# A change to a kernel

A Trainium2 kernel in raw Bass. Each change is traced through the code before it is run; then its result is given, and at the end why.

## The inputs

The reference program's inputs, by name, type and shape:

~~~text
L0_attn_x: float32 [8, 512, 128]
L0_attn_wq: float32 [128, 128]
L0_attn_wk: float32 [128, 128]
L0_attn_wv: float32 [128, 128]
L0_attn_wo: float32 [128, 128]
L0_ffn_Wg: float32 [8, 128]
L0_ffn_W1: float32 [8, 352, 128]
L0_ffn_W2: float32 [8, 128, 352]
L0_ffn_W3: float32 [8, 352, 128]
L1_attn_Wq: float32 [128, 128]
L1_attn_Wk: float32 [128, 128]
L1_attn_Wv: float32 [128, 128]
L1_attn_lambda_params: float32 [4]
L1_attn_g1: float32 [128]
L1_attn_g2: float32 [8]
L1_attn_g3: float32 [128]
L1_attn_W1: float32 [128, 128]
L1_attn_W2: float32 [128, 128]
L1_ffn_router_w: float32 [160, 128]
L1_ffn_expert_bias: float32 [160]
L1_ffn_w_gate: float32 [160, 64, 128]
L1_ffn_w_down: float32 [160, 128, 64]
L1_ffn_w_gate_shared: float32 [64, 128]
L1_ffn_w_down_shared: float32 [128, 64]
~~~

## The kernel

This version passes the check below. Parts that the changes do not touch are left out, as marked.

~~~python
import concourse.bass as bass
from concourse import mybir
from contextlib import ExitStack
import numpy as np
F32 = mybir.dt.float32
BF16 = mybir.dt.bfloat16
I32, U32 = mybir.dt.int32, mybir.dt.uint32
ALU = mybir.AluOpType
ACT = mybir.ActivationFunctionType
AX = mybir.AxisListType
P = 128
D = 128
NB = 8
L = 512
T = L // P
H = 16
HD = D // H
HA = HD + 1
E0, HID0 = 8, 352
U0 = E0 * HID0 // P
E1, INTER = 160, 64
TOPK1 = 8
LAG = 2
RH = 3
TILES = E1 + NB * L * TOPK1 // P
Q = 4
GROUPS = 2 * -(-TILES // (2 * Q * NB))
NG = GROUPS * NB
NJ = NG * Q
JB = -(-NJ // P)
LN_EPS = 1e-5
ATT_EPS = 1e-6
RMS_EPS = float(np.finfo(np.float32).eps)
LAMBDA_INIT = 0.8 - 0.6 * float(np.exp(-0.3 * 0))
SCALE1 = 1.0 / float(np.sqrt(D // 2))
PER_BATCH = dict(
# ... lines 37 to 56 left out
LINKS = dict(dve_link=105, dve_link2=41, dve_link3=42)
class Seen:
    def __init__(self, sems):
        self.sems, self.count, self.reg, self.first = sems, {n: 0 for n in sems}, None, 0
        self.readers = {}
    def value(self, name, count):
        if self.reg is None:
            return count
        return (self.reg - self.first) * self.sems[name][1] + count
    def next(self, name, by=1):
        self.count[name] += by
        for names in self.readers.values():
            if name in names:
                names.remove(name)
        return self.sems[name][0], self.value(name, self.count[name])
    def lag(self, name, by):
        c = self.count[name] + 1 - by
        return None if c <= 0 and self.reg is None else (self.sems[name][0], self.value(name, c))
    def bank(self, bank):
        return [self.next(n) for n in list(self.readers.pop(bank, []))]
    def loop(self, reg, first):
        self.reg, self.first, self.entry = reg, first, dict(self.count)
    def loop_end(self, trips):
        for n, (_, per) in self.sems.items():
            got = self.count[n] - self.entry[n]
            assert got in (0, per), f"{n}: {got} events in the loop's body, {per} declared"
            self.count[n] += got * (trips - 1)
        self.reg = None
STEPS = {0: ["res_silu"], 1: ["res_gate"], 2: ["res_T"], 3: ["res_norm"], 6: ["xn1_T"], 7: ["xn1T_copy"],
         8: ["router1"], 9: ["probs1"], 10: ["topk1"], 14: ["rank"], 15: ["place"], 40: ["scatter"],
         18: ["norm0"], 21: ["xn0_T"], 22: ["xn0T_copy"], 23: ["router0"], 24: ["exp0"], 25: ["topk0"], 29: ["cw0_T"],
         30: ["cw0T_copy"], 83: ["wo"], 84: ["s0"]}
for t in range(T):
    for at, name in ((0, "qkv0"), (1, "rope"), (3, "qk_T"), (4, "qkT_copy"), (5, "scores_a"), (6, "mask_a"),
                     (8, "scores_b"), (9, "mask_b"), (10, "av"), (11, "o_norm"), (12, "o_T"), (12, "oT_copy")):
        STEPS.setdefault(31 + 13 * t + at, []).append((name, t))
RES = {"res_silu", "res_gate", "res_T", "res_norm", "xn1_T", "xn1T_copy", "router1", "probs1", "topk1", "rank", "place",
       "scatter"}
STEPS1 = {1: ["xg", "shared_up"], 2: ["shared_down"]}
for t in range(T):
    for at, name in ((1, "qkv1"), (1, "elu1"), (2, "mix1"), (3, "a1_T")):
        STEPS1.setdefault(3 * t + at, []).append((name, t))
STEPS1[12] += ["a1T_copy", "ffh1", "gelu1"]
STEPS1[13] = ["ffo1", "s1"]
def beside(table, u, want):
    for s in table.get(u, []):
        name, t = s if isinstance(s, tuple) else (s, 0)
        if ("res" if name in RES else "pre") in want:
            yield name, t
def build(nc, a, out):
    ctx = ExitStack()
    with ctx:
        def sb(name, shape, dt=F32):
            return ctx.enter_context(nc.sbuf_tensor(name, shape, dt))
        def dram(name, shape, dt=F32):
            return nc.dram_tensor(name, shape, dt, kind="Internal").ap()
        w1_0, w3_0 = sb("w1_0", [P, U0 * P]), sb("w3_0", [P, U0 * P])
        w2_0 = sb("w2_0", [P, U0, D])
        wg_1 = sb("wg_1", [P, E1 * INTER])
        wd_1 = sb("wd_1", [P, E1 // 2 * D])
# ... lines 117 to 121 left out
        before, onesb = sb("before", [P, P], BF16), sb("onesb", [P, P], BF16)
# ... lines 123 to 136 left out
        dn, rc, o0, oT = sb("dn", [P, H]), sb("rc", [P, H]), sb("o0", [P, H, HD]), sb("oT", [P, L])
# ... lines 138 to 140 left out
        xr, x1n, xn1, xn1Tn = sb("xr", [P, T, D]), sb("x1n", [P, T, D]), sb("xn1", [P, T, D]), sb("xn1Tn", [P, L])
# ... lines 142 to 166 left out
        a1b, a1T, gl, s1b, sg, shb = xn1, oT, sT0, x1n, pT, xr
        idxc = idx
        xg = w1_0[:, 0:2 * Q * D].rearrange("p (r q d) -> p r q d", r=2, q=Q)
# ... lines 170 to 175 left out
        rows = dram("rows", (NJ * P, D))
        y_d = dram("y_rows", (NG * Q * P, D))
        tab_d = dram("tile_table", (2, JB * P), I32)
        x1_d, s1_d, sh_d = dram("x1_d", (NB, P, T, D)), dram("s1_d", (NB, P, T, D)), dram("sh_d", (NB, P, T, D))
        xn1T_d, pp_d = dram("xn1T_d", (NB, P, L)), dram("pp_d", (NB, P, 2, T, E1))
        ps = {n: ctx.enter_context(nc.psum_tensor(n, [P, 512], F32)) for n in ("G0", "G1", "B", "V", "ACC", "U", "X0", "X1")}
        G, B, V = [ps["G0"], ps["G1"]], ps["B"], ps["V"]
        ACC, U, X0, X1 = ps["ACC"], ps["U"], ps["X0"], ps["X1"]
        sems = {n: (ctx.enter_context(nc.semaphore(n)), LINKS.get(n, per)) for n, per in PER_BATCH.items()}
        sem = {n: s for n, (s, _) in sems.items()}
        loaded = {n: ctx.enter_context(nc.semaphore(f"{n}_loaded")) for n in ("small", "f0", "w1", "zeros", "tab")}
        once = {n: ctx.enter_context(nc.semaphore(n)) for n in ("const_ready", "zero_ready", "coef_in", "coef_exp", "half_in", "half_ps",
# ... lines 188 to 194 left out
        block = ctx.enter_context(nc.Block())
        def layer0(seen, fori, f0):
            f0(-1, False, {"pre"})
            f0(0, True, {"pre"})
            f0(1, True, {"res", "pre"})
            f0(2, True, {"res", "pre"})
            with fori(3, NB - 1) as g:
                seen.loop(g, 3)
                f0(g, True, {"res", "pre"})
                seen.loop_end(NB - 4)
            f0(NB - 1, True, {"res"})
            f0(NB, False, {"res"})
        def per_batch(seen, fori, f, first=0):
            f(0)
            with fori(1, NB) as b:
                seen.loop(b, 1)
                f(b)
                seen.loop_end(NB - 1)
        def done(eng, name, n):
            if not (isinstance(n, int) and n < 0):
                eng.wait_ge(sem[name], n + 1)
        def settled(eng, seen, name, by=1):
            if seen.count[name]:
                eng.wait_ge(sem[name], seen.value(name, seen.count[name]))
            seen.next(name, by)
        @block.sync
        def _(sp):
            seen = Seen(sems)
            def load(dst, src, name):
                sp.dma_start(dst, src).then_inc(sem[name], 16)
            load(xs[:], x_v[0], "x_loaded")
            load(xr[:], x_v[0], "xr_loaded")
            for t, n in small:
                sp.dma_start(t[:], a[n]).then_inc(loaded["small"], 16)
            for t, n in ((w1_0, "w1_0"), (w3_0, "w3_0"), (w2_0, "w2_0")):
                sp.dma_start(t[:], a[n]).then_inc(loaded["f0"], 16)
            sp.wait_ge(once["zero_ready"], 1)
            sp.dma_start(rows.rearrange("(p j r) d -> p j (r d)", p=P, r=T), oT[:].unsqueeze(1).broadcast_to([P, NJ // T, L]))\
                .then_inc(loaded["zeros"], 16)
            for t, n in ((wg_1, "wg_1"), (wd_1, "wd_1"), (wgs, "wgs"), (wds, "wds")):
                sp.dma_start(t[:], a[n]).then_inc(loaded["w1"], 16)
            def f0(b, units, want, more_x=True):
                if "res" in want:
                    sp.wait_ge(*seen.next("x1_ready"))
                    load(x1_d[b - 1], x1n[:], "x1_stored")
                    if not (isinstance(b, int) and b >= NB):
                        load(xr[:], x_v[b], "xr_loaded")
                if "pre" in want:
                    sp.wait_ge(*seen.next("xn0_ready"))
                    if more_x:
                        load(xs[:], x_v[b + 2], "x_loaded")
                if "res" in want:
                    sp.wait_ge(*seen.next("xn1T_ready"))
                    load(xn1T_d[b - 1], xn1Tn[:], "xn1T_stored")
                    sp.wait_ge(*seen.next("places_ready"))
                    load(pp_d[b - 1], pp[:], "pp_stored")
# ... lines 251 to 260 left out
            f0(NB, False, {"res"})
            sp.wait_ge(once["tab_ready"], 1)
            sp.dma_start(tab_d.rearrange("f (k p) -> p f k", p=P), tabi[:], allow_slow_non_contiguous=True).then_inc(once["tab_out"], 16)
            sp.wait_ge(once["tab_out"], 16)
            sp.dma_start(tabs, tab_d.rearrange("f (o j) -> o f j", o=1)).then_inc(loaded["tab"], 16)
            sp.wait_ge(loaded["tab"], 16)
            sp.wait_ge(sem["scattered"], 16 * T * TOPK1 * NB)
            sp.wait_ge(loaded["zeros"], 16)
            sp.wait_ge(sem["x1_stored"], 16 * NB)
            sp.wait_ge(sem["xn1T_stored"], 16 * NB)
            sp.wait_ge(sem["pp_stored"], 16 * NB)
            rows_v = rows.rearrange("(g q p) d -> g p q d", q=Q, p=P)
            def load_rows(n, par):
                done(sp, "xt_ps", n - 2)
                load(xg[:, par, :, :], rows_v[n], f"rows{par}_loaded")
            y_v = y_d.rearrange("(g q p) d -> g p q d", q=Q, p=P)
            def store_y(n, par):
                done(sp, "y_ready", n)
                sp.dma_start(y_v[n], ys[:, par, :].rearrange("p (q d) -> p q d", q=Q)).then_inc(once[f"yst{par}"], 16)
            LAGY = 5
            def layer1(b):
                for u in range(GROUPS):
                    n = b * GROUPS + u
                    if u == 1:
                        settled(sp, seen, "xg_ready")
                        settled(sp, seen, "sg_ps")
                        load(xin[:], xn1T_d[b], "xin_loaded")
                    load_rows(n, u % 2)
                    if not (isinstance(b, int) and n < LAGY):
                        store_y(n - LAGY, (u - LAGY) % 2)
                    if u == 6:
                        sp.wait_ge(*seen.next("sh_ready"))
                        load(sh_d[b], shb[:], "sh_stored")
                sp.wait_ge(*seen.next("s1_ready"))
                load(s1_d[b], s1b[:], "s1_stored")
            per_batch(seen, sp.Fori, layer1)
            for n in range(NG - LAGY, NG):
                store_y(n, n % 2)
            sp.wait_ge(sem["s1_stored"], 16 * NB)
            sp.wait_ge(sem["sh_stored"], 16 * NB)
            def end(b):
                load(pp[:], pp_d[b], "ppf_loaded")
                load(x1f[:], x1_d[b], "x1f_loaded")
                load(s1f[:], s1_d[b], "s1f_loaded")
                load(shf[:], sh_d[b], "shf_loaded")
                sp.wait_ge(*seen.next("out_ready"))
                load(out_v[b], outs[:], "out_stored")
            per_batch(seen, sp.Fori, end)
            sp.wait_ge(sem["out_stored"], 16 * NB)
        @block.tensor
        def _(pe):
            seen = Seen(sems)
            def reuse(bank):
                for s, v in seen.bank(bank):
                    pe.wait_ge(s, v)
            def transposes(bank, src, name):
                for t in range(T):
                    last = nc.tensor.transpose(ps[bank][:, t * P:(t + 1) * P], src(t), ident[:])
                last.then_inc(sem[name], 1)
            def s_xn0_T(t):
                pe.wait_ge(*seen.next("xn0_ready"))
                reuse("X0")
                transposes("X0", lambda t: xn0[:, t, :], "xn0T_ps")
                seen.readers["X0"] = ["xn0T_ready"]
            def s_router0(t):
                pe.wait_ge(*seen.next("xn0T_ready"))
                reuse("X1")
                for t in range(T):
                    last = nc.tensor.matmul(X1[:, t * E0:(t + 1) * E0], xn0Tn[:, t * P:(t + 1) * P], wr0[:], start=True, stop=True)
                last.then_inc(sem["lg0_ps"], 1)
                seen.readers["X1"] = ["e0_in"]
            def s_cw0_T(t):
                pe.wait_ge(*seen.next("cw0_ready"))
                reuse("X1")
                xb = X1[:, :].bitcast(BF16)
                for t in range(T):
                    last = nc.tensor.transpose(xb[0:3 * E0, t * P:(t + 1) * P],
                                               cwp0[:, t, :, :].rearrange("p a e -> p (a e)"), identb[:])
                last.then_inc(sem["cw0T_ps"], 1)
                seen.readers["X1"] = ["cw0T_ready"]
            def s_qkv0(t):
                reuse("X0")
                nc.tensor.matmul(X0[:, 0:3 * D], xn0Tn[:, t * P:(t + 1) * P], wqkv0[:], start=True, stop=True)\
                    .then_inc(sem["qkv0_ps"], 1)
                seen.readers["X0"] = ["rope_ready", "v0_ready"]
            def s_qk_T(t):
                pe.wait_ge(*seen.next("qk0_ready"))
                reuse("X1")
                nc.tensor.transpose(X1[:, 0:P], qk[:, 0:D], ident[:])
                nc.tensor.transpose(X1[:, P:2 * P], qk[:, D:2 * D], ident[:]).then_inc(sem["qkT0_ps"], 1)
                seen.readers["X1"] = ["qkT0_ready", "qm_ready"]
            def score(g, bank):
                reuse(bank)
                nc.tensor.matmul(ps[bank][:, :], qkT[32 * g:32 * g + 32, P:2 * P], qm[32 * g:32 * g + 32, :, :],
                                 start=True, stop=True).then_inc(sem["sc_ps"], 1)
                seen.readers[bank] = ["at_ready"]
# ... lines 357 to 365 left out
            def s_scores_b(t):
                pe.wait_ge(*seen.next("at_ready"))
                score_now(2, "X0")
                pe.wait_ge(*seen.next("at_ready"))
                score_now(3, "X1")
            def score_now(g, bank):
                nc.tensor.matmul(ps[bank][:, :], qkT[32 * g:32 * g + 32, P:2 * P], qm[32 * g:32 * g + 32, :, :],
                                 start=True, stop=True).then_inc(sem["sc_ps"], 1)
                seen.readers[bank] = []
# ... lines 375 to 385 left out
            def s_o_T(t):
                pe.wait_ge(*seen.next("o0_ready"))
                reuse("X1")
                nc.tensor.transpose(X1[:, 0:P], o0[:].rearrange("p h m -> p (h m)"), ident[:]).then_inc(sem["oT_ps"], 1)
                seen.readers["X1"] = ["oT_ready"]
            def s_wo(t):
                pe.wait_ge(*seen.next("oT_ready"))
                reuse("X0")
                nc.tensor.matmul(X0[:, :], wo0[:], oT[:], start=True, stop=True).then_inc(sem["sT0_ps"], 1)
                seen.readers["X0"] = ["sT0_ready"]
            def s_res_T(t):
                pe.wait_ge(*seen.next("pT0_ready"))
                reuse("X0")
                transposes("X0", lambda t: pT[:, t * P:(t + 1) * P], "p0_ps")
                seen.readers["X0"] = ["x1_ready"]
            def s_xn1_T(t):
                pe.wait_ge(*seen.next("xn1_ready"))
                reuse("X1")
                transposes("X1", lambda t: xn1[:, t, :], "xn1T_ps")
                seen.readers["X1"] = ["xn1T_ready"]
# ... lines 406 to 428 left out
            def s_qkv1(t):
                reuse("X0")
                nc.tensor.matmul(X0[:, 0:3 * D], xgT[:, t * P:(t + 1) * P], wqkv1[:], start=True, stop=True)\
                    .then_inc(sem["qkv1_ps"], 1)
                seen.readers["X0"] = ["mn1_ready", "mx1_ready", "v1_ready"]
            def s_a1_T(t):
                pe.wait_ge(*seen.next("a1_ready"))
                if t == 0:
                    reuse("X1")
                nc.tensor.transpose(X1[:, t * P:(t + 1) * P], a1b[:, t, :], ident[:]).then_inc(sem["a1T_ps"], 1)
                seen.readers["X1"] = ["a1T_ready"] if t == T - 1 else []
            def s_xg(t):
                pe.wait_ge(*seen.next("xg_ready"))
            def s_shared_up(t):
                reuse("U")
                nc.tensor.matmul(U[0:INTER, :], wgs[:], xin[:], start=True, stop=True).then_inc(sem["sg_ps"], 1)
                seen.readers["U"] = ["sg_ready"]
            def s_shared_down(t):
                pe.wait_ge(*seen.next("sg_ready"))
                reuse("X1")
                for t in range(T):
                    last = nc.tensor.matmul(X1[:, t * P:(t + 1) * P], sg[0:INTER, t * P:(t + 1) * P], wds[:], start=True, stop=True)
                last.then_inc(sem["sh_ps"], 1)
                seen.readers["X1"] = ["sh_ready"]
            def s_ffh1(t):
                pe.wait_ge(*seen.next("a1T_ready"))
                reuse("U")
                nc.tensor.matmul(U[:, :], wf1[:], a1T[:], start=True, stop=True).then_inc(sem["h1_ps"], 1)
                seen.readers["U"] = ["gl_ready"]
            def s_ffo1(t):
                pe.wait_ge(*seen.next("gl_ready"))
                reuse("X0")
                for t in range(T):
                    last = nc.tensor.matmul(X0[:, t * P:(t + 1) * P], gl[:, t * P:(t + 1) * P], wf2[:], start=True, stop=True)
                last.then_inc(sem["o1_ps"], 1)
                seen.readers["X0"] = ["s1_ready"]
            steps = {n[2:]: f for n, f in locals().items() if n.startswith("s_")}
            def others(table, u, want):
                for name, t in beside(table, u, want):
                    if name in steps:
                        steps[name](t)
            def f0(b, units, want):
                if units:
                    pe.wait_ge(*seen.next("rot_ready"))
                for s in range(4 * (U0 + LAG)):
                    u, part = divmod(s, 4)
                    if units and u < U0 and part == 0:
                        free = seen.lag("g_ps", 2)
                        if free:
                            pe.wait_ge(sem["silu_ready"], free[1])
                        nc.tensor.matmul(G[u % 2][:, :], w1_0[:, u * P:(u + 1) * P], xn0T[:], start=True, stop=True).then_inc(sem["g_ps"], 1)
                        seen.next("g_ps")
                    if units and u < U0 and part == 1:
                        free = seen.lag("up_ps", 1)
                        if free:
                            pe.wait_ge(sem["hu_ready"], free[1])
                        nc.tensor.matmul(U[:, :], w3_0[:, u * P:(u + 1) * P], xn0T[:], start=True, stop=True).then_inc(sem["up_ps"], 1)
                        seen.next("up_ps")
                    if units and u < U0 and part == 2:
                        free = seen.lag("b_ps", 1)
                        if free:
                            pe.wait_ge(sem["hw_ready"], free[1])
                        nc.tensor.matmul(B[:, :], sel0[:, u * P:(u + 1) * P], cw0T[:], start=True, stop=True).then_inc(sem["b_ps"], 1)
                        seen.next("b_ps")
                    if units and u >= LAG and part == 3:
                        v = u - LAG
                        if v == 0:
                            reuse("ACC")
                        pe.wait_ge(*seen.next("hw_ready"))
                        nc.tensor.matmul(ACC[:, :], w2_0[:, v, :], hw[:, v % RH, :], start=(v == 0), stop=(v == U0 - 1))\
                            .then_inc(sem["acc_done" if v == U0 - 1 else "down_done"], 1)
                    others(STEPS, s, want)
                if units:
                    seen.readers["ACC"] = ["gT0_ready"]
            pe.wait_ge(loaded["small"], 16 * len(small))
            pe.wait_ge(once["const_ready"], 1)
            pe.wait_ge(loaded["f0"], 48)
            layer0(seen, pe.Fori, f0)
            pe.wait_ge(once["half_in"], 1)
            for bank in ("X0", "X1", "V"):
                reuse(bank)
            for k in range(JB):
                last = nc.tensor.matmul(X0[:, k * P:(k + 1) * P], parj[:, k:k + 1].broadcast_to([P, P]), ident[:], start=True, stop=True)
            last.then_inc(once["half_ps"], 1)
            pe.wait_ge(once["half_ready"], 1)
            pe.wait_ge(loaded["w1"], 64)
            pe.wait_ge(loaded["tab"], 16)
            pe.wait_ge(once["phase2"], 1)
            def columns(field, n, high):
                _, at = nc.values_load_multi_w_load_instructions(
                    tabs[0:1, field, bass.ds(n * Q, Q)], engines=[mybir.EngineType.PE], min_val=0, max_val=high,
                    skip_runtime_bounds_check_because="the table's experts are held below E1")
                return at
            def group(n, b, u, stages):
                def has(k):
                    return k in stages and not (isinstance(b, int) and b == 0 and u < k)
                if has(0):
                    pe.wait_ge(sem[f"rows{u % 2}_loaded"], (b * (GROUPS // 2) + u // 2 + 1) * 16)
                    done(pe, "xt_ready", n - 1)
                    for q in range(Q):
                        last = nc.tensor.transpose(G[0][:, q * P:(q + 1) * P], xg[:, u % 2, q, :], ident[:])
                    last.then_inc(sem["xt_ps"], 1)
                if has(1):
                    done(pe, "xt_ready", n - 1)
                    done(pe, "gt_ready", n - 2)
                    at = columns(0, n - 1, (E1 - 1) * INTER)
                    for q in range(Q):
                        last = nc.tensor.matmul(B[:, q * INTER:(q + 1) * INTER], xgTt[:, q * P:(q + 1) * P],
                                                wg_1[:, bass.ds(at[q], INTER)], start=True, stop=True)
                    last.then_inc(sem["gt_ps"], 1)
                if has(2):
                    done(pe, "gt_ready", n - 2)
                    done(pe, "ht_ready", n - 3)
                    for q in range(Q):
                        last = nc.tensor.transpose(V[:, q * P:(q + 1) * P], h1d[:, q, :, :].rearrange("p a i -> p (a i)"), ident[:])
                    last.then_inc(sem["ht_ps"], 1)
                if has(3):
                    done(pe, "ht_ready", n - 3)
                    done(pe, "y_ready", n - 4)
                    at = columns(1, n - 3, (E1 // 2 - 1) * D)
                    for q in range(Q):
                        last = nc.tensor.matmul(ACC[:, q * P:(q + 1) * P], hT[:, q * P:(q + 1) * P],
                                                wd_1[:, bass.ds(at[q], D)], start=True, stop=True)
                    last.then_inc(sem["y_ps"], 1)
            def layer1(b):
                for u in range(GROUPS):
                    group(b * GROUPS + u, b, u, {0, 1, 2, 3})
                    others(STEPS1, u, {"pre"})
            per_batch(seen, pe.Fori, layer1)
            for k in range(1, 4):
                group(NG - 1 + k, NB, 10 ** 6, set(range(k, 4)))
        @block.scalar
        def _(act):
            seen = Seen(sems)
            def copy(dst, src, after, name):
                if after:
                    act.wait_ge(*seen.next(after))
                nc.scalar.activation(dst, src, ACT.Copy).then_inc(sem[name], 1)
            def s_xn0T_copy(t):
                settled(act, seen, "rot_ready")
                copy(xn0Tn[:], X0[:, :], "xn0T_ps", "xn0T_ready")
            def s_exp0(t):
                act.wait_ge(*seen.next("e0_in"))
                nc.scalar.activation(e0[:], l0[:], ACT.Exp).then_inc(sem["e0_ready"], 1)
            def s_cw0T_copy(t):
                copy(cw0Tn[:], X1[:, :].bitcast(BF16)[0:3 * E0, 0:L], "cw0T_ps", "cw0T_ready")
            def s_rope(t):
                act.wait_ge(*seen.next("rope_ready"))
                nc.scalar.activation(qk[:], rr[:], ACT.Relu).then_inc(sem["qk0_ready"], 1)
                copy(vaug[:, :, 0:HD], X0[:, 2 * D:3 * D].rearrange("p (h m) -> p h m", h=H), None, "v0_ready")
            def s_qkT_copy(t):
                copy(qkT[:], X1[:, 0:2 * P], "qkT0_ps", "qkT0_ready")
            def s_oT_copy(t):
                copy(oT[:, t * P:(t + 1) * P], X1[:, 0:P], "oT_ps", "oT_ready")
            def s_s0(t):
                settled(act, seen, "s_rot_ready")
                copy(sT0n[:], X0[:, :], "sT0_ps", "sT0_ready")
            def s_res_silu(t):
                act.wait_ge(*seen.next("acc_done"))
                nc.scalar.activation(gT[:], ACC[:, :], ACT.Silu).then_inc(sem["gT0_ready"], 1)
            def s_xn1T_copy(t):
                settled(act, seen, "xn1T_stored", 16)
                copy(xn1Tn[:], X1[:, :], "xn1T_ps", "xn1T_ready")
            def s_probs1(t):
                act.wait_ge(*seen.next("lg1a_ready"))
                act.wait_ge(*seen.next("lg1b_ready"))
                nc.scalar.activation(pr, place, ACT.Sigmoid).then_inc(sem["probs_ready"], 1)
            def s_elu1(t):
                act.wait_ge(*seen.next("mx1_ready"))
                nc.scalar.activation(v1[:], X0[:, 2 * D:3 * D], ACT.Copy, scale=r1c[:, t:t + 1]).then_inc(sem["v1_ready"], 1)
                act.wait_ge(*seen.next("mn1_ready"))
                nc.scalar.activation(ex1[:], mn1[:], ACT.Exp).then_inc(sem["ex1_ready"], 1)
            def s_shared_up(t):
                act.wait_ge(*seen.next("sg_ps"))
                nc.scalar.activation(sg[0:INTER, :], U[0:INTER, :], ACT.Silu).then_inc(sem["sg_ready"], 1)
            def s_shared_down(t):
                act.wait_ge(*seen.next("sh_ps"))
                settled(act, seen, "sh_stored", 16)
                nc.scalar.activation(shb[:], X1[:, :].rearrange("p (t d) -> p t d", t=T), ACT.Copy).then_inc(sem["sh_ready"], 1)
            def s_a1T_copy(t):
                act.wait_ge(*seen.next("a1T_ps", T))
                nc.scalar.activation(a1T[:], X1[:, :], ACT.Copy).then_inc(sem["a1T_ready"], 1)
            def s_gelu1(t):
                act.wait_ge(*seen.next("h1_ps"))
                nc.scalar.activation(gl[:], U[:, :], ACT.Gelu).then_inc(sem["gl_ready"], 1)
            steps = {n[2:]: f for n, f in locals().items() if n.startswith("s_")}
            def others(table, u, want):
                for name, t in beside(table, u, want):
                    if name in steps:
                        steps[name](t)
            def f0(b, units, want):
                for s in range(4 * U0):
                    u, part = divmod(s, 4)
                    if units and part == (1 if s > 4 else 1):
                        act.wait_ge(*seen.next("g_ps"))
                        if u >= 2:
                            act.wait_ge(*seen.next("hw_ready"))
                        nc.scalar.activation(hs[:, u % 2, :], G[u % 2][:, :], ACT.Silu).then_inc(sem["silu_ready"], 1)
                    others(STEPS, s, want)
                if units:
                    seen.next("hw_ready", 2)
            act.wait_ge(once["coef_in"], 2)
            nc.scalar.activation(lw[:, 2:4], lw[:, 0:2], ACT.Exp).then_inc(once["coef_exp"], 1)
            layer0(seen, act.Fori, f0)
            def group(n, b, u, stages):
                def has(k):
                    return k in stages and not (isinstance(b, int) and b == 0 and u < k)
                if has(0):
                    done(act, "xt_ps", n)
                    done(act, "gt_ps", n - 1)
                    nc.scalar.activation(xgTt[:], G[0][:, :], ACT.Copy).then_inc(sem["xt_ready"], 1)
                if has(1):
                    done(act, "gt_ps", n - 1)
                    done(act, "ht_ps", n - 2)
                    nc.scalar.activation(h1d[:], B[:, 0:Q * INTER].rearrange("p (q i) -> p q i", q=Q).unsqueeze(2)
                                         .broadcast_to([P, Q, 2, INTER]), ACT.Silu).then_inc(sem["gt_ready"], 1)
                if has(3):
                    done(act, "y_ps", n - 3)
                    par = (u - 3) % 2 if u < 10 ** 6 else (n - 3) % 2
                    if not (isinstance(b, int) and b == 0 and u < 5):
                        k = (b * (GROUPS // 2) + (u - 3) // 2) if u < 10 ** 6 else (n - 3) // 2
                        act.wait_ge(once[f"yst{par}"], k * 16)
                    nc.scalar.activation(ys[:, par, :], ACC[:, :], ACT.Copy).then_inc(sem["y_ready"], 1)
            def layer1(b):
                for u in range(GROUPS):
                    group(b * GROUPS + u, b, u, {0, 1, 3})
                    others(STEPS1, u, {"pre"})
            act.wait_ge(once["phase2"], 1)
            per_batch(seen, act.Fori, layer1)
            for k in range(1, 4):
                group(NG - 1 + k, NB, 10 ** 6, {1, 3} if k == 1 else {3})
            def end(b):
                act.wait_ge(*seen.next("sum_ready"))
                nc.scalar.activation(g1[:], acc[:].rearrange("p t d -> p (t d)"), ACT.Silu).then_inc(sem["g1_ready"], 1)
            per_batch(seen, act.Fori, end)
        @block.gpsimd
        def _(pool):
            seen = Seen(sems)
            def rsqrt(v, name="rsq"):
                pool.wait_ge(*seen.next(name + "_in"))
                nc.gpsimd.tensor_tensor(v, v, neg_half[:, 0:v.shape[1]], ALU.pow).then_inc(sem[name + "_ready"], 1)
            def waited(name):
                if seen.count[name]:
                    pool.wait_ge(sem[name], seen.value(name, seen.count[name]))
                seen.next(name)
                nc.gpsimd.tensor_tensor(ppause[:], neg_half[:, 0:1], neg_half[:, 0:1], ALU.mult).then_inc(sem[name], 1)
            def s_norm0(t):
                rsqrt(rs[:])
            def s_res_norm(t):
                rsqrt(rs[:])
                rsqrt(r1[:])
            def s_scatter(t):
                pool.wait_ge(*seen.next("idx_ready"))
                waited("pool_link")
                for t in range(T):
                    for k in range(TOPK1):
                        pool.indirect_dma_start(rows, bass.IndirectOffsetOnAxis(ap=idx[:, t * 8 + k:t * 8 + k + 1], axis=0), xn1[:, t, :], None)\
                            .then_inc(sem["scattered"], 16)
            def s_mix1(t):
                pool.wait_ge(*seen.next("k1_ready"))
                pool.wait_ge(*seen.next("v1_ready"))
                k = qk1[:, D:2 * D].rearrange("p (h e) -> p e h", h=H).unsqueeze(2).broadcast_to([P, HD, HD, H])
                v = v1[:].rearrange("p (h d) -> p d h", h=H).unsqueeze(1).broadcast_to([P, HD, HD, H])
                nc.gpsimd.tensor_tensor(prodA, k, v, ALU.mult).then_inc(sem["prod1_ready"], 1)
                rsqrt(ss1[:], "rsq1")
                rsqrt(rd1[:], "rsq1")
            steps = {n[2:]: f for n, f in locals().items() if n.startswith("s_")}
            def others(n, table, want):
                for u in range(n):
                    for name, t in beside(table, u, want):
                        if name in steps:
                            steps[name](t)
            nc.gpsimd.memset(oT[:], 0.0).then_inc(once["zero_ready"], 1)
            nc.gpsimd.memset(neg_half[:], -0.5).then_inc(once["neg_ready"], 1)
            pool.wait_ge(once["neg_ready"], 1)
            pool.wait_ge(loaded["zeros"], 16)
            layer0(seen, pool.Fori, lambda b, un, w: others(4 * U0, STEPS, w))
            pool.wait_ge(once["phase2"], 1)
            per_batch(seen, pool.Fori, lambda b: others(GROUPS, STEPS1, {"pre"}))
            for par in range(2):
                pool.wait_ge(once[f"yst{par}"], 16 * NG // 2)
            def end(b):
                for t in range(T):
                    if t == 0:
                        pool.wait_ge(*seen.next("idxc_ready"))
                    c = seen.count["gathered_used"] - 1
                    if c > 0 or seen.reg is not None:
                        pool.wait_ge(sem["gathered_used"], seen.value("gathered_used", c))
                    seen.next("gathered_used")
                    waited("pool_link3")
                    for k in range(TOPK1):
                        pool.indirect_dma_start(y8[:, t % 2, k, :], None, y_d, bass.IndirectOffsetOnAxis(ap=idxc[:, t * 8 + k:t * 8 + k + 1], axis=0))\
                            .then_inc(sem[f"gath{t % 2}"], 16)
            per_batch(seen, pool.Fori, end)
        @block.vector
        def _(dve):
            seen = Seen(sems)
            LK = ["dve_link"]
            def link(ins):
                seen.next(LK[0])
                ins.then_inc(sem[LK[0]], 1)
                return ins
            def join():
                dve.wait_ge(sem[LK[0]], seen.value(LK[0], seen.count[LK[0]]))
            def join_alone():
                join()
                nc.vector.memset(pause[:], 0.0)
            def rsqrt(ins, name="rsq"):
                ins.then_inc(sem[name + "_in"], 1)
                dve.wait_ge(*seen.next(name + "_ready"))
# ... lines 739 to 749 left out
            def parts(cw, rest, out_p, name):
                link(nc.vector.tensor_copy(out_p(0), cw))
                join()
                link(nc.vector.tensor_tensor(rest, cw, out_p(0), ALU.subtract))
                join()
                link(nc.vector.tensor_copy(out_p(1), rest))
                join()
                nc.vector.tensor_tensor(out_p(2), rest, out_p(1), ALU.subtract).then_inc(sem[name], 1)
            def s_norm0(t):
                dve.wait_ge(*seen.next("x_loaded", 16))
                norm(xs, xn0, "xn0_ready")
            def s_exp0(t):
                dve.wait_ge(*seen.next("lg0_ps"))
                lgt = X1[:, 0:T * E0].rearrange("p (t e) -> p t e", t=T)
                link(nc.vector.tensor_reduce(mx0[:], lgt, AX.X, ALU.max))
                join()
                nc.vector.tensor_tensor(l0[:], lgt, mx0[:].unsqueeze(2).broadcast_to([P, T, E0]), ALU.subtract).then_inc(sem["e0_in"], 1)
            def s_topk0(t):
                dve.wait_ge(*seen.next("e0_ready"))
# ... lines 769 to 803 left out
            def s_qkT_copy(t):
                dve.wait_ge(*seen.next("qkT0_ready"))
                nc.vector.tensor_tensor(qm[:], qkT[:, 0:P].unsqueeze(1).broadcast_to([P, 4, P]),
                                        headm[:].unsqueeze(2).broadcast_to([P, 4, P]), ALU.mult).then_inc(sem["qm_ready"], 1)
            def mask(g):
                dve.wait_ge(*seen.next("sc_ps"))
                nc.vector.tensor_tensor(att[:, g, :].rearrange("p (r i) -> p r i", r=4),
                                        (X0, X1)[g % 2][:, :].rearrange("p (r i) -> p r i", r=4),
                                        causal[:].unsqueeze(1).broadcast_to([P, 4, P]), ALU.mult).then_inc(sem["at_ready"], 1)
            def s_mask_a(t):
                mask(0)
                mask(1)
            def s_mask_b(t):
                mask(2)
                mask(3)
# ... lines 819 to 835 left out
            def s_res_gate(t):
                dve.wait_ge(*seen.next("gT0_ready"))
                dve.wait_ge(*seen.next("s_rot_ready"))
                nc.vector.tensor_tensor(pT[:], sT0[:], gT[:], ALU.mult).then_inc(sem["pT0_ready"], 1)
            def s_res_norm(t):
                dve.wait_ge(*seen.next("p0_ps"))
                dve.wait_ge(*seen.next("xr_loaded", 16))
                settled(dve, seen, "x1_stored", 16)
                nc.vector.tensor_tensor(x1n[:], xr[:], X0[:, :].rearrange("p (t d) -> p t d", t=T), ALU.add).then_inc(sem["x1_ready"], 1)
                dve.wait_ge(*seen.next("x1_ready"))
                settled(dve, seen, "scattered", 16 * T * TOPK1)
# ... lines 847 to 853 left out
            def s_probs1(t):
                dve.wait_ge(*seen.next("lg1_ps"))
                settled(dve, seen, "pp_stored", 16)
                for i, (bank, done_) in enumerate(((X0, "lg1a_ready"), (V, "lg1b_ready"))):
                    nc.vector.tensor_tensor(place[:, 2 * i:2 * i + 2, :], bank[:, 0:2 * E1].rearrange("p (t e) -> p t e", t=2),
                                            bias1[:].unsqueeze(1).broadcast_to([P, 2, E1]), ALU.add).then_inc(sem[done_], 1)
            def s_topk1(t):
                dve.wait_ge(*seen.next("probs_ready"))
# ... lines 862 to 875 left out
            def s_place(t):
# ... lines 877 to 906 left out
                for i, (bank, done_) in enumerate(((X0, "ranka_read"), (X1, "rankb_read"))):
                    nc.vector.tensor_tensor(place[:, 2 * i:2 * i + 2, :], bank[:, 0:2 * E1].rearrange("p (t e) -> p t e", t=2),
                                            base[:].unsqueeze(1).broadcast_to([P, 2, E1]), ALU.add).then_inc(sem[done_], 1)
                dve.wait_ge(*seen.next("ranka_read"))
                dve.wait_ge(*seen.next("rankb_read"))
# ... lines 912 to 932 left out
            def s_xg(t):
                dve.wait_ge(*seen.next("xin_loaded", 16))
                link(nc.vector.tensor_copy(r1c[:], r1all[:, bres[0], :]))
                nc.vector.tensor_scalar(xgT, xin[:], g1c[:, 0:1], None, ALU.mult).then_inc(sem["xg_ready"], 1)
                join()
# ... lines 938 to 973 left out
            def s_s1(t):
                dve.wait_ge(*seen.next("o1_ps"))
                settled(dve, seen, "s1_stored", 16)
                nc.vector.tensor_tensor(s1b[:], a1b[:], X0[:, :].rearrange("p (t d) -> p t d", t=T), ALU.add).then_inc(sem["s1_ready"], 1)
            steps = {n[2:]: f for n, f in locals().items() if n.startswith("s_")}
            def others(table, u, want):
                for name, t in beside(table, u, want):
                    if name in steps:
                        steps[name](t)
            def f0(b, units, want):
                bres[0] = b - 1
                if units:
                    dve.wait_ge(*seen.next("xn0T_ready"))
                    dve.wait_ge(*seen.next("cw0T_ready"))
                    settled(dve, seen, "acc_done")
                    link(nc.vector.tensor_copy(cw0T[:], cw0Tn[:]))
                    nc.vector.tensor_copy(xn0T[:], xn0Tn[:]).then_inc(sem["rot_ready"], 1)
                for s in range(4 * U0):
                    u, part = divmod(s, 4)
                    if units and part == 2:
                        dve.wait_ge(*seen.next("silu_ready"))
                        dve.wait_ge(*seen.next("up_ps"))
                        nc.vector.tensor_tensor(hs[:, u % 2, :], hs[:, u % 2, :], U[:, :], ALU.mult).then_inc(sem["hu_ready"], 1)
                        dve.wait_ge(*seen.next("hu_ready"))
                        dve.wait_ge(*seen.next("b_ps"))
                        if u >= RH:
                            dve.wait_ge(*seen.next("down_done"))
                        nc.vector.tensor_tensor(hw[:, u % RH, :], hs[:, u % 2, :], B[:, :], ALU.mult).then_inc(sem["hw_ready"], 1)
                    if units and s == 4:
                        dve.wait_ge(*seen.next("sT0_ready"))
                        if "res" in want:
                            dve.wait_ge(sem["pT0_ready"], seen.value("pT0_ready", seen.count["pT0_ready"] + 1))
                        nc.vector.tensor_copy(sT0[:], sT0n[:]).then_inc(sem["s_rot_ready"], 1)
                    others(STEPS, s, want)
                if "res" in want:
                    seen.next("pT0_ready")
                if units:
                    seen.next("down_done", RH - 1)
            dve.wait_ge(loaded["small"], 16 * len(small))
            nc.vector.memset(sc0[:], -1.0)
            nc.vector.memset(idxy[:], 0)
            for v, x in ((run, 1.0), (ones1, 1.0), (pages, 0.0), (given, 0.0), (shift, 0.0), (ej, 0.0)):
                link(nc.vector.memset(v[:], x))
            nc.vector.memset(vaug[:], 1.0).then_inc(once["const_ready"], 1)
            lm = lam[:].rearrange("p (a b) -> p a b", b=2)
            nc.vector.tensor_tensor(lw[:, 0:2], lm[:, :, 0], lm[:, :, 1], ALU.mult).then_inc(once["coef_in"], 1)
            link(nc.vector.memset(coef[:], SCALE1))
            nc.vector.tensor_scalar(g2r[:], g2r[:], 1.0 - LAMBDA_INIT, None, ALU.mult).then_inc(once["coef_in"], 1)
            dve.wait_ge(once["coef_exp"], 1)
            link(nc.vector.tensor_tensor(lw[:, 0:1], lw[:, 2:3], lw[:, 3:4], ALU.subtract))
            join()
# ... lines 1025 to 1036 left out
            join()
            nc.vector.tensor_scalar(tabi[:, 1, :], hj[:], float(D), None, ALU.mult).then_inc(once["tab_ready"], 1)
            nc.vector.scalar_tensor_tensor(parj[:], hj[:], -2.0, ej[:], ALU.mult, ALU.add).then_inc(once["half_in"], 1)
            dve.wait_ge(once["half_ps"], 1)
            nc.vector.tensor_scalar(half_of, X0[:, :], hid[:, 0:1], None, ALU.is_equal).then_inc(once["half_ready"], 1)
            dve.wait_ge(once["half_ready"], 1)
            dve.wait_ge(sem["scattered"], 16 * T * TOPK1 * NB)
            dve.wait_ge(sem["x1_stored"], 16 * NB)
            dve.wait_ge(sem["xn1T_stored"], 16 * NB)
            dve.wait_ge(sem["pp_stored"], 16 * NB)
            nc.vector.memset(pause[:], 0.0).then_inc(once["phase2"], 1)
            LK[0] = "dve_link2"
            def group(n, b, u):
                if isinstance(b, int) and b == 0 and u < 2:
                    return
                done(dve, "ht_ps", n - 2)
                done(dve, "y_ps", n - 3)
                nc.vector.tensor_tensor(hT[:].rearrange("p (q r) -> p q r", q=Q), V[:, :].rearrange("p (q r) -> p q r", q=Q),
                                        half_of[:, bass.ds((n - 2) * Q, Q)].unsqueeze(2).broadcast_to([P, Q, P]), ALU.mult)\
                    .then_inc(sem["ht_ready"], 1)
            def layer1(b):
                bres[0] = b
                for u in range(GROUPS):
                    group(b * GROUPS + u, b, u)
                    others(STEPS1, u, {"pre"})
            per_batch(seen, dve.Fori, layer1)
            for k in range(1, 3):
                group(NG - 1 + k, NB, 10 ** 6)
            LK[0] = "dve_link3"
            nc.vector.tensor_copy(idxc[:], idxy[:, 0, :]).then_inc(sem["idxc_ready"], 1)
            def end(b):
                dve.wait_ge(*seen.next("ppf_loaded", 16))
                nc.vector.memset(pause[:], 0.0)
                for t in range(T):
                    link(nc.vector.max(p8[:, t, :], place[:, t, :]))
                join()
                for t in range(T):
                    for k in range(TOPK1):
                        link(nc.vector.scalar_tensor_tensor(terms[:, t * TOPK1 + k, :], place[:, t, :], p8[:, t, k:k + 1], pr[:, t, :], ALU.is_equal, ALU.mult,
                                                            accum_out=w8[:, t, k:k + 1]))
                join()
                link(nc.vector.tensor_tensor(w8[:], w8[:], s8all[:, b, :].unsqueeze(2).broadcast_to([P, T, 8]), ALU.mult))
                join()
                for t in range(T):
                    dve.wait_ge(*seen.next(f"gath{t % 2}", 16 * TOPK1))
                    if t == T - 1:
                        dve.wait_ge(sem["gath0"], seen.value("gath0", seen.count["gath0"]))
                        nc.vector.tensor_copy(idxc[:], idxy[:, b + 1, :]).then_inc(sem["idxc_ready"], 1)
                    y = y8[:, t % 2, :, :]
                    link(nc.vector.tensor_tensor(y, y, w8[:, t, :].unsqueeze(2).broadcast_to([P, 8, D]), ALU.mult))
                    join()
                    nc.vector.tensor_reduce(acc[:, t, :], y.rearrange("p k d -> p d k"), AX.X, ALU.add).then_inc(sem["gathered_used"], 1)
                    dve.wait_ge(*seen.next("gathered_used"))
                dve.wait_ge(*seen.next("shf_loaded", 16))
                nc.vector.tensor_tensor(acc[:], acc[:], shf[:], ALU.add).then_inc(sem["sum_ready"], 1)
                dve.wait_ge(*seen.next("g1_ready"))
                dve.wait_ge(*seen.next("s1f_loaded", 16))
                link(nc.vector.tensor_tensor(s1f[:], s1f[:], g1[:].rearrange("p (t d) -> p t d", t=T), ALU.mult))
                join()
                dve.wait_ge(*seen.next("x1f_loaded", 16))
                settled(dve, seen, "out_stored", 16)
                nc.vector.tensor_tensor(outs[:], x1f[:], s1f[:], ALU.add).then_inc(sem["out_ready"], 1)
            per_batch(seen, dve.Fori, end)
def kernel(**inputs):
# ... lines 1101 to 1109 left out
    def tiles(w, n):
        return w.reshape(n, P, D).transpose(1, 0, 2)
    def rows(v):
        return _np.broadcast_to(v.reshape(1, -1), (P, v.size))
    inv_freq = (f4(1.0) / _np.power(f4(10000.0), _np.arange(0, HD, 2, dtype=f4) / f4(HD), dtype=f4)).astype(f4)
# ... lines 1115 to 1119 left out
    sel0 = _np.tile((_np.arange(U0 * P)[None, :] // HID0 == _np.arange(E0)[:, None]), (3, 1))
# ... lines 1121 to 1156 left out
    for name, v in given.items():
        v = _np.ascontiguousarray(v)
        arrays[f"in_{name}"] = v
        aps[name] = nc.dram_tensor(f"in_{name}", v.shape, _mybir.dt.from_np(v.dtype), kind="ExternalInput").ap()
    out = nc.dram_tensor("out_dram", (NB * L, D), F32, kind="ExternalOutput").ap()
# ... lines 1162 to 1165 left out
~~~

## The check

Each version is built for the chip and then run in the instruction-level simulator with its race detector on. The run must end, and the outputs must be finite and agree with the reference within bounds. A version can fail by a data race, a semaphore race, a deadlock, NaN or inf, wrong values, a read of memory that it has not written, or a refusal by the build. The simulator fills memory that was never written with NaN and refuses most reads of bytes that still belong to an earlier tile.

## Change 1, to the kernel above

~~~diff
--- before.py
+++ after.py
@@ -92,16 +92,19 @@
         STEPS.setdefault(31 + 13 * t + at, []).append((name, t))
 RES = {"res_silu", "res_gate", "res_T", "res_norm", "xn1_T", "xn1T_copy", "router1", "probs1", "topk1", "rank", "place",
        "scatter"}
-STEPS1 = {1: ["xg", "shared_up"], 2: ["shared_down"]}
+STEPS1 = {1: [("a1_T", T - 1), "a1T_copy", "xg"], 2: ["ffh1", "gelu1"], 3: ["ffo1", "s1"], 4: ["shared_up"],
+          5: ["shared_down"]}
 for t in range(T):
-    for at, name in ((1, "qkv1"), (1, "elu1"), (2, "mix1"), (3, "a1_T")):
-        STEPS1.setdefault(3 * t + at, []).append((name, t))
-STEPS1[12] += ["a1T_copy", "ffh1", "gelu1"]
-STEPS1[13] = ["ffo1", "s1"]
+    for at, name in ((4, "mix1"), (6, "a1_T")):
+        if 3 * t + at < GROUPS:
+            STEPS1.setdefault(3 * t + at, []).append((name, t))
+    for at, name in ((4, "qkv1"), (4, "elu1")):
+        STEPS1.setdefault(3 * (t - 1) + at, []).append((name, t))
+LATE = {("a1_T", T - 1), ("a1T_copy", 0), ("ffh1", 0), ("gelu1", 0), ("ffo1", 0), ("s1", 0)}
 def beside(table, u, want):
     for s in table.get(u, []):
         name, t = s if isinstance(s, tuple) else (s, 0)
-        if ("res" if name in RES else "pre") in want:
+        if ("res" if name in RES else "late" if (name, t) in LATE else "pre") in want:
             yield name, t
 def build(nc, a, out):
     ctx = ExitStack()
@@ -210,6 +213,8 @@
                 seen.loop(b, 1)
                 f(b)
                 seen.loop_end(NB - 1)
+        def now(b):
+            return {"pre"} if isinstance(b, int) and b == 0 else {"late", "pre"}
         def done(eng, name, n):
             if not (isinstance(n, int) and n < 0):
                 eng.wait_ge(sem[name], n + 1)
@@ -229,7 +234,7 @@
             for t, n in ((w1_0, "w1_0"), (w3_0, "w3_0"), (w2_0, "w2_0")):
                 sp.dma_start(t[:], a[n]).then_inc(loaded["f0"], 16)
             sp.wait_ge(once["zero_ready"], 1)
-            sp.dma_start(rows.rearrange("(p j r) d -> p j (r d)", p=P, r=T), oT[:].unsqueeze(1).broadcast_to([P, NJ // T, L]))\
+            sp.dma_start(rows.rearrange("(p j r) d -> p j (r d)", p=P, r=T), x1n[:].rearrange("p t d -> p (t d)").unsqueeze(1).broadcast_to([P, NJ // T, L]))\
                 .then_inc(loaded["zeros"], 16)
             for t, n in ((wg_1, "wg_1"), (wd_1, "wd_1"), (wgs, "wgs"), (wds, "wds")):
                 sp.dma_start(t[:], a[n]).then_inc(loaded["w1"], 16)
@@ -281,7 +286,7 @@
             def layer1(b):
                 for u in range(GROUPS):
                     n = b * GROUPS + u
-                    if u == 1:
+                    if u == 0:
                         settled(sp, seen, "xg_ready")
                         settled(sp, seen, "sg_ps")
                         load(xin[:], xn1T_d[b], "xin_loaded")
@@ -291,11 +296,14 @@
                     if u == 6:
                         sp.wait_ge(*seen.next("sh_ready"))
                         load(sh_d[b], shb[:], "sh_stored")
-                sp.wait_ge(*seen.next("s1_ready"))
-                load(s1_d[b], s1b[:], "s1_stored")
+                    if u == 4 and "late" in now(b):
+                        sp.wait_ge(*seen.next("s1_ready"))
+                        load(s1_d[b - 1], s1b[:], "s1_stored")
             per_batch(seen, sp.Fori, layer1)
             for n in range(NG - LAGY, NG):
                 store_y(n, n % 2)
+            sp.wait_ge(*seen.next("s1_ready"))
+            load(s1_d[NB - 1], s1b[:], "s1_stored")
             sp.wait_ge(sem["s1_stored"], 16 * NB)
             sp.wait_ge(sem["sh_stored"], 16 * NB)
             def end(b):
@@ -468,6 +476,8 @@
                     if name in steps:
                         steps[name](t)
             def f0(b, units, want):
+                if isinstance(b, int) and b == 0:
+                    pe.wait_ge(loaded["f0"], 48)
                 if units:
                     pe.wait_ge(*seen.next("rot_ready"))
                 for s in range(4 * (U0 + LAG)):
@@ -502,7 +512,6 @@
                     seen.readers["ACC"] = ["gT0_ready"]
             pe.wait_ge(loaded["small"], 16 * len(small))
             pe.wait_ge(once["const_ready"], 1)
-            pe.wait_ge(loaded["f0"], 48)
             layer0(seen, pe.Fori, f0)
             pe.wait_ge(once["half_in"], 1)
             for bank in ("X0", "X1", "V"):
@@ -553,10 +562,12 @@
             def layer1(b):
                 for u in range(GROUPS):
                     group(b * GROUPS + u, b, u, {0, 1, 2, 3})
-                    others(STEPS1, u, {"pre"})
+                    others(STEPS1, u, now(b))
             per_batch(seen, pe.Fori, layer1)
             for k in range(1, 4):
                 group(NG - 1 + k, NB, 10 ** 6, set(range(k, 4)))
+            for u in range(GROUPS):
+                others(STEPS1, u, {"late"})
         @block.scalar
         def _(act):
             seen = Seen(sems)
@@ -652,11 +663,13 @@
             def layer1(b):
                 for u in range(GROUPS):
                     group(b * GROUPS + u, b, u, {0, 1, 3})
-                    others(STEPS1, u, {"pre"})
+                    others(STEPS1, u, now(b))
             act.wait_ge(once["phase2"], 1)
             per_batch(seen, act.Fori, layer1)
             for k in range(1, 4):
                 group(NG - 1 + k, NB, 10 ** 6, {1, 3} if k == 1 else {3})
+            for u in range(GROUPS):
+                others(STEPS1, u, {"late"})
             def end(b):
                 act.wait_ge(*seen.next("sum_ready"))
                 nc.scalar.activation(g1[:], acc[:].rearrange("p t d -> p (t d)"), ACT.Silu).then_inc(sem["g1_ready"], 1)
@@ -698,13 +711,16 @@
                     for name, t in beside(table, u, want):
                         if name in steps:
                             steps[name](t)
-            nc.gpsimd.memset(oT[:], 0.0).then_inc(once["zero_ready"], 1)
+            nc.gpsimd.memset(x1n[:], 0.0).then_inc(once["zero_ready"], 1)
             nc.gpsimd.memset(neg_half[:], -0.5).then_inc(once["neg_ready"], 1)
             pool.wait_ge(once["neg_ready"], 1)
-            pool.wait_ge(loaded["zeros"], 16)
-            layer0(seen, pool.Fori, lambda b, un, w: others(4 * U0, STEPS, w))
+            def f0(b, units, want):
+                if isinstance(b, int) and b == 1:
+                    pool.wait_ge(loaded["zeros"], 16)
+                others(4 * U0, STEPS, want)
+            layer0(seen, pool.Fori, f0)
             pool.wait_ge(once["phase2"], 1)
-            per_batch(seen, pool.Fori, lambda b: others(GROUPS, STEPS1, {"pre"}))
+            per_batch(seen, pool.Fori, lambda b: others(GROUPS, STEPS1, now(b)))
             for par in range(2):
                 pool.wait_ge(once[f"yst{par}"], 16 * NG // 2)
             def end(b):
@@ -981,6 +997,8 @@
                     if name in steps:
                         steps[name](t)
             def f0(b, units, want):
+                if isinstance(b, int) and b == 1:
+                    dve.wait_ge(loaded["zeros"], 16)
                 bres[0] = b - 1
                 if units:
                     dve.wait_ge(*seen.next("xn0T_ready"))
@@ -1058,10 +1076,12 @@
                 bres[0] = b
                 for u in range(GROUPS):
                     group(b * GROUPS + u, b, u)
-                    others(STEPS1, u, {"pre"})
+                    others(STEPS1, u, now(b))
             per_batch(seen, dve.Fori, layer1)
             for k in range(1, 3):
                 group(NG - 1 + k, NB, 10 ** 6)
+            for u in range(GROUPS):
+                others(STEPS1, u, {"late"})
             LK[0] = "dve_link3"
             nc.vector.tensor_copy(idxc[:], idxy[:, 0, :]).then_inc(sem["idxc_ready"], 1)
             def end(b):
~~~

### Trace

**1. The diff, hunk by hunk.**
- `STEPS1` is rebuilt. `LATE` names a1_T(3), a1T_copy, ffh1, gelu1, ffo1 and s1, which move to the next batch. `beside` gains the class "late".
- `now(b)` gives {"pre"} for b = 0 and {"late","pre"} otherwise.
- The zero source for `rows` becomes `x1n` instead of `oT` (SP and the gpsimd memset).
- SP: the `xin` load moves to u == 0. The `s1_d[b-1]` store moves to u == 4, with one extra store after the loop.
- PE: the wait on `loaded["f0"]` moves into `f0(0)`. `others` takes `now(b)`, and a late tail is added.
- ACT: `now(b)` and a late tail.
- gpsimd: the zeros wait moves to `f0(1)`, and `now(b)` is used.
- DVE: a zeros wait in `f0(1)`, `now(b)`, and a late tail.

**2. The schedule by hand.** TILES = 160 + 256 = 416, GROUPS = 2·7 = 14, NG = 112.
- u=1: a1_T(3), a1T_copy, xg, qkv1(0), elu1(0).
- u=2: ffh1, gelu1. u=3: ffo1, s1.
- u=4: shared_up, mix1(0), qkv1(1), elu1(1). u=5: shared_down. u=6: a1_T(0).
- u=7: mix1(1), qkv1(2), elu1(2). u=9: a1_T(1).
- u=10: mix1(2), qkv1(3), elu1(3). u=12: a1_T(2). u=13: mix1(3).

a1_T(3) would land at 15, so `if 3 * t + at < GROUPS` drops it there and the explicit entry at u=1 supplies it. Each step occurs exactly once per body.

**3. Zeros from x1n.** Is the shape right? `x1n` is [P, 4, 128]; flattened it is [P, 512], broadcast to [P, 112, 512], which matches the destination. The memset increments `zero_ready` and SP waits on it. The first printed write of `x1n` is in `s_res_norm`, first reached in `f0(1)`, where DVE now does `dve.wait_ge(loaded["zeros"], 16)`. The scatter into `rows` also first occurs in `f0(1)`, behind the gpsimd wait. `oT` no longer carries zeros, so its early write in `f0(-1)` harms nothing. The body of `norm` is left out.

**4. PE's f0 wait.** `f0(-1, False, ...)` issues no unit matmuls, since `units` is false. `f0(0)` waits for 48 before its first read of `w1_0`. That order holds.

**5. Bank X0 on PE.** In the b=0 call, qkv1(1), (2) and (3) consume the readers of t=0, 1, 2, so mn1, mx1 and v1 stand at 3 counts each. In the loop body, qkv1(0) consumes the fourth. ffo1 consumes t=0, qkv1(1) consumes `s1_ready`, and qkv1(2) and (3) consume t=1 and t=2. That is four and one per trip. For b=1 the s1_ready value is 1, which is s1 of batch 0. The accounting agrees.

**6. Banks X1 and U on PE.** a1_T(0) at u=6 calls `reuse("X1")` and gets sh_ready. Does anything overwrite X1 before a1_T(3) at the next u=1? Shared_down comes at u=5, after a1T_copy, and PE waits for `a1T_ready` in ffh1. U is written by ffh1 at u=2; PE takes gl_ready in ffo1 before shared_up at u=4. Both banks are covered.

**7. ACT counts.** a1T_copy waits `seen.next("a1T_ps", T)`. ACT's count is 0 after b=0. At b=1 the value is 4: three transposes from batch 0 plus a1_T(3). At b=7 it is 28, and in the tail 32. PE's a1_ready stands at 3 after b=0; the body's first value is 4. These match.

**8. Can SP deadlock at u == 4?** SP has already loaded rows for u=0..4 and stored n-5 when it waits for `s1_ready`. Producing s1 needs the engines only up to u=3, whose rows and ys slots are served. At u=6 the sh_ready wait needs u=5 on PE and ACT, also served. The `xin` load at u=0 waits for xg_ready and sg_ps of the previous batch (u=1 and u=4), both long reachable. No cycle appears.

**9. a1b across the batch boundary.** s1 reads `a1b` at u=3 on DVE; its o1_ps wait puts it behind PE's read for a1_T(3). mix1(0) is the next printed place for its rewrite, at u=4, later on the same engine. The body of `s_mix1` is partly left out, as is the storage of `xgT`; the verdict does not use them.

**10. The reuse of s1b.** `s1b` is `x1n`. Writer: `s_s1` on DVE. Reader: the SP DMA `load(s1_d[b - 1], s1b[:], "s1_stored")`. What keeps the write after the earlier DMA's read? The only candidate printed is `settled(dve, seen, "s1_stored", 16)`, and `settled` is:

`if seen.count[name]:` emit the wait; then `seen.next(name, by)`.

This test runs while the program is written, once for the whole Fori body.
- b=0: `now(0)` is {"pre"}, so `s_s1` is not called and DVE's count of s1_stored remains 0.
- Body, b=1..7: `seen.loop(b, 1)` does not change the count. At s1 the count is 0, so the branch is false and no wait is emitted; then the count becomes 16. `loop_end` sees 16 events, an allowed number, and raises the count to 112.
- Tail: the count is 112, so the wait for 112 is emitted there only.

In the earlier version s1 ran in the b=0 call, leaving a count of 16 at loop entry, so the body carried the wait.

**11. Does another wait order it?** Take b=1: DVE writes s1b at u=3, s1_ready becomes 1, and SP issues the store of s1_d[0] at u=4. At b=2, u=3, DVE writes s1b again. Its o1_ps wait depends on PE and ACT; PE's s1_ready wait reports the DVE write, not the DMA's read. SP waits on s1_stored only after the loop. DVE does wait on `xin_loaded`, a later DMA from SP, but the Trainium skill's page "DMA: Bandwidth & Descriptors" says completion is not FIFO per issuing engine and that the ordering available to a kernel is the completion semaphore of the DMA itself. Thus nothing orders the DMA's read of s1b against the b=2 write, and the same gap repeats through b=7.

**12. Other settled calls.** xg_ready, sg_ps and sh_stored are all touched in the b=0 call, so their bodies keep their waits. Only s1_stored loses its wait, since s1 is the only late step that uses `settled`.

**13. Weighing.** The banks, the late counts, the zeros move and SP's order all close. The missing s1_stored wait is fixed in the emitted program on every schedule. In time the store would usually be finished nearly a batch earlier, so values may well come out right, yet the accesses stay unordered. The forecast is that the race detector reports the DVE write of `s1b`/`x1n` against the DMA store of s1 at the second loop trip.

Verdict before the run: it fails with a data race (chance of passing: 7 in 100).

### Result

The version passed the check.

## Why change 1 passed

A near version failed with a data race:

~~~text
RaceCondition: Single-core race (core 0)
WRITE(oT) without proper synchronization with prior op READ(oT) that updates zeros_loaded to 16, but this WRITE only waited on zeros_loaded >= 0. The prior op is SDMA packets on HWDGE queue of SP (qSPDynamicHW) engines 0,1,2,3,4,5,6,7,8,9,10,11,12,13,14,15 (#29 on engine 0).
Prior Instruction I-82 :  SP DMACopy wait:S[zero_ready]>=1 out=[dt.float32@rows_set:[[512, 14336], [1, 1], [1, 512]]] in=[dt.float32@oT_set:[[512, 128], [0, 112], [1, 512]]] queue=qSPDynamicHW mode=Copy oob_is_err=True cce_op=AluOpType.bypass single_packet=False ant_dge_precooked=False  update:S[zeros_loaded]+=16
[cut]
~~~

From that version to this one:

~~~diff
--- before.py
+++ after.py
@@ -235,5 +235,5 @@
                 sp.dma_start(t[:], a[n]).then_inc(loaded["f0"], 16)
             sp.wait_ge(once["zero_ready"], 1)
-            sp.dma_start(rows.rearrange("(p j r) d -> p j (r d)", p=P, r=T), oT[:].unsqueeze(1).broadcast_to([P, NJ // T, L]))\
+            sp.dma_start(rows.rearrange("(p j r) d -> p j (r d)", p=P, r=T), x1n[:].rearrange("p t d -> p (t d)").unsqueeze(1).broadcast_to([P, NJ // T, L]))\
                 .then_inc(loaded["zeros"], 16)
             for t, n in ((wg_1, "wg_1"), (wd_1, "wd_1"), (wgs, "wgs"), (wds, "wds")):
@@ -712,5 +712,5 @@
                         if name in steps:
                             steps[name](t)
-            nc.gpsimd.memset(oT[:], 0.0).then_inc(once["zero_ready"], 1)
+            nc.gpsimd.memset(x1n[:], 0.0).then_inc(once["zero_ready"], 1)
             nc.gpsimd.memset(neg_half[:], -0.5).then_inc(once["neg_ready"], 1)
             pool.wait_ge(once["neg_ready"], 1)
@@ -998,4 +998,6 @@
                         steps[name](t)
             def f0(b, units, want):
+                if isinstance(b, int) and b == 1:
+                    dve.wait_ge(loaded["zeros"], 16)
                 bres[0] = b - 1
                 if units:
~~~

The zero source is the place the near version broke. Its DMA read `oT`, and the message reports a WRITE(oT) against that READ with `zeros_loaded >= 0`. `s_oT_copy` belongs to "pre", so it runs in `f0(-1, False, {"pre"})`, while the change had moved the gpsimd wait to `b == 1`; that copy is the likely writer. Here the source is `x1n`, whose first printed write is `s_res_norm`, a "res" step first run in `f0(1)`. DVE now passes `dve.wait_ge(loaded["zeros"], 16)` there. Gpsimd's own wait covers the scatter into `rows`.

The other risk is `s1b`, also `x1n`. The body's `settled(dve, seen, "s1_stored", 16)` does emit no wait. But SP issues the batch 0 store at b=1, u=4, then the `xin` load at b=2, u=0, on the same queue. DVE waits for that load in `s_xg` (u=1) before writing `s1b` at u=3. The Trainium skill's page "DMA: Bandwidth & Descriptors" says that, within one queue of one SDMA engine, a later descriptor's completion means the earlier one has finished reading. Both copies have 128 partitions, so k = 16 and the same engines. Only the read of `s1b` has to be finished. The rule is from the page. That the checker uses the same rule is likely; no message shows it.

On a chip. No chip run of this version is shown, and a pass in the simulator leaves that open.

The trace in hindsight. Step 11 went wrong. It named `xin_loaded` and dismissed it because "completion is not FIFO per issuing engine". That warning concerns a later DMA on fewer engines. The access at risk here is the store's source read, and the same page guarantees finished reading behind a later completion on one engine's queue. Counting k for both copies (16 and 16) and noting the order store, `xin` load, `s_xg`, `s_s1` would have shown it before the run. Step 10's finding that the body lacks an `s1_stored` wait is right: the count is 0 at entry, 112 after `loop_end`, and the tail waits for 112. Step 13 is right that the wait is missing on every schedule; its claim that the accesses stay unordered, and the race it forecast from that, are false. Step 3 was right about `x1n`.

To carry over. When a change drops a completion wait on a DMA that reads a buffer, check whether the writer waits for the full count of a later DMA on the same queue and the same engines. That orders the earlier DMA's reads.
